# A change to a kernel

A Trainium2 kernel in raw Bass. Each change is traced through the code before it is run; then its result is given, and at the end why.

## The inputs

From the reference program:

~~~python
kernel_name = 'mk_recurrent_d2_jaxref_r4_34e7bc'
~~~

The reference program's inputs, by name, type and shape:

~~~text
L0_attn_x: float32 [1, 4096, 256]
L0_attn_log_A_real: float32 [256, 64]
L0_attn_A_imag: float32 [256, 64]
L0_attn_C_re: float32 [256, 64]
L0_attn_C_im: float32 [256, 64]
L0_attn_log_dt: float32 [256]
L0_attn_D: float32 [256]
L0_attn_ln_w: float32 [256]
L0_attn_ln_b: float32 [256]
L0_ffn_weight: float32 [256, 256]
L0_ffn_disha: float32 [64, 256]
L1_attn_Wqkv: float32 [256, 768]
L1_attn_Wo: float32 [256, 256]
L1_attn_conv_w: float32 [256, 7]
L1_ffn_Wg: float32 [256, 32]
L1_ffn_W1: float32 [32, 256, 128]
L1_ffn_W2: float32 [32, 128, 256]
L1_ffn_W3: float32 [32, 256, 128]
L1_ffn_Ws1: float32 [256, 256]
L1_ffn_Ws2: float32 [256, 256]
L1_ffn_Ws3: float32 [256, 256]
~~~

## The kernel

This version passes the check below. Parts that the changes do not touch are left out, as marked.

~~~python
from contextlib import ExitStack
import concourse.bass as bass
from concourse import mybir
F32 = mybir.dt.float32
BF16 = mybir.dt.bfloat16
I32 = mybir.dt.int32
U32 = mybir.dt.uint32
ALU = mybir.AluOpType
ACT = mybir.ActivationFunctionType
AX_X = mybir.AxisListType.X
P = 128
T, D = 4096, 256
NC = T // P
NST = 64
GH = 8
# ... lines 16 to 20 left out
NJ = T // P
NH, DH = 8, 32
NE, TOPK = 32, 4
HM, HS = 128, 256
CAP = 4 * T * TOPK // NE
GT = 256
NGR = T * TOPK // GT + NE
SLOTS = NGR * GT
SHIFTS = [64, 32, 16, 8, 4, 2, 1]
OFFSETS = [0] + [1 << i for i in range(12)]
RING = 4
KCONV = 7
LEAD = KCONV - 1
# ... lines 34 to 37 left out
        self.eng, self.sem, self.n = eng, sem, 0
# ... lines 39 to 42 left out
class Core:
# ... lines 44 to 50 left out
    def sb(self, name, shape, dt=F32):
        return self.stack.enter_context(self.nc.sbuf_tensor(name, shape, dt, side=self.side))
    def ps(self, name, shape, dt=F32):
        return self.stack.enter_context(self.nc.psum_tensor(name, shape, dt))
    def sem(self, name):
        Core.used.append(self.nc.alloc_semaphore(name=name))
        return Core.used[-1]
# ... lines 58 to 70 left out
def make_identity(pool, link, tile, base=0, step=-1):
    link(pool.memset(tile, 0.0))
    link(pool.affine_select(out=tile, in_=tile, compare_op=ALU.not_equal, fill=1.0, base=base,
                            pattern=[[step, P]], channel_multiplier=1))
# ... lines 75 to 79 left out
def stage_norm_gate0(nc, x, weight, disha, ident, anti, XN, G0, zero, xs_dram):
    KD = D // P
    with Core(nc) as k:
# ... lines 83 to 92 left out
        xT = [k.sb(f"a_xT{b}", [P, KD, P]) for b in range(2)]
        tp = [k.ps(f"a_tp{b}", [P, KD, P]) for b in range(2)]
        gp = [k.ps(f"a_gp{b}", [P, D]) for b in range(2)]
        wt = k.ps("a_wt", [P, KD, D])
        x_in = [k.sem(f"a_x_in{i}") for i in range(4)]
# ... lines 98 to 103 left out
        tp_ready, xT_ready = k.sem("a_tp_ready"), k.sem("a_xT_ready")
        gp_ready, g_ready = k.sem("a_gp_ready"), k.sem("a_g_ready")
        with nc.Block() as block:
# ... lines 107 to 153 left out
            def _(act):
# ... lines 155 to 160 left out
                def move(c, b):
                    act.wait_ge(tp_ready, c + 1)
                    act.copy(xT[b][:], tp[b][:]).then_inc(xT_ready, 1)
                def gate(c, b):
# ... lines 165 to 183 left out
                def transposes(c, b):
                    pe.wait_ge(xf_ready, c + 1)
                    for d in range(KD):
                        last = pe.transpose(tp[b][:, d, :], xf[b][:, d * P:(d + 1) * P], ident[:])
                    last.then_inc(tp_ready, 1)
# ... lines 189 to 210 left out
def stage_s4d_constants(nc, log_a_re, a_im, c_re, c_im, log_dt, ident, turns, DP, CMH, CML, MR, MRN, MI, WR, WQ,
                        zero, xs_dram):
    with Core(nc) as k:
# ... lines 214 to 218 left out
        tp = k.ps("b_tp", [P, 4, P])
# ... lines 220 to 336 left out
def stage_s4d_states(nc, turns, DP, CMH, CML, MR, MRN, MI, ident, anti, XN, KT, S, v_dram):
    KP = 7
    with Core(nc) as k:
# ... lines 340 to 346 left out
        V = [k.sb(f"c_v{b}", [P, 2, GH, P]) for b in range(2)]
# ... lines 348 to 365 left out
        def columns(a, g, n):
            return a[:, bass.ds(g * GH, GH)].unsqueeze(2).to_broadcast([P, GH, n])
# ... lines 368 to 375 left out
        with nc.Block() as block:
# ... lines 377 to 397 left out
                def step(g, b, at):
                    if at != NG - 1:
                        magnitudes(g + 1, 1 - b, at >= 1)
                    if at >= 2:
                        pool.wait_ge(v_stored[b], 8 * (g - b) if at == 2 else 8 * (NG - 2))
                        pool.wait_ge(kt_ready, g - 1)
                    pool.wait_ge(vh_ready, g + 1)
                    pool.tensor_tensor(VP[b][:, 1], V[b][:], VP[b][:, 0], ALU.subtract).then_inc(vl_ready, 1)
# ... lines 406 to 431 left out
                def step(g, b, at):
                    if at != NG - 1:
                        phase(g + 1, 1 - b)
                    ve.wait_ge(ea_ready, g + 1)
                    ve.wait_ge(trig_ready, g + 1)
                    if at >= 2:
                        ve.wait_ge(vl_ready, g - 1)
                    ve.tensor_tensor(V[b][:, 0, :, :], ea[b][:], co[b][:], ALU.mult).then_inc(v_half, 1)
                    ve.tensor_tensor(V[b][:, 1, :, :], ea[b][:], si[b][:], ALU.mult).then_inc(v_ready, 1)
                    if at >= 1:
                        add_to_states(g - 1, 1 - b)
# ... lines 443 to 462 left out
                def step(g, b, at):
                    act.wait_ge(v_ready, g + 1)
                    if at >= 2:
                        act.wait_ge(v_stored[b], 8 * (g - b) if at == 2 else 8 * (NG - 2))
                    act.copy(VP[b][:, 0], V[b][:]).then_inc(vh_ready, 1)
                    if at != NG - 1:
                        trig(g + 1, 1 - b, at >= 1)
                    if at >= 1:
                        act.wait_ge(bp_ready, g)
                    act.wait_ge(xp_ready, g + 1)
                    act.copy(xg[:], xp[:]).then_inc(xg_ready, 1)
                    act.wait_ge(vtp_ready, g + 1)
                    for q in range(4):
                        ins = act.copy(VT[:, q, :, :], vtp[:, q, :, :])
                    ins.then_inc(vt_ready, 1)
                    if at >= 1:
                        take_taps(g - 1)
# ... lines 480 to 494 left out
                def step(g, b, at):
                    pe.matmul(xp[:], anti[:], XN4[:, :, :, bass.ds(g * GH, GH)],
                              start=True, stop=True).then_inc(xp_ready, 1)
                    pe.wait_ge(v_ready, g + 1)
                    for m in range(2 * GH):
                        last = pe.transpose(vtp[:, m // 4, m % 4, :], V[b][:, m // GH, m % GH, :], ident[:])
                    last.then_inc(vtp_ready, 1)
                    if at >= 1:
                        taps(g - 1, 1 - b, at >= 2)
                    pe.wait_ge(xg_ready, g + 1)
                    pe.wait_ge(vt_ready, g + 1)
                    if at >= 2:
                        pe.wait_ge(s_ready, g - 1)
                    for m in range(2 * GH):
                        for q in range(2):
                            half = slice(q * NST, (q + 1) * NST)
                            last = pe.matmul(bp[b][half, m // GH, m % GH, :], VT[:, m // 4, m % 4, half],
                                             xg[:, :, q, m % GH], start=True, stop=True)
                    last.then_inc(bp_ready, 1)
# ... lines 514 to 517 left out
            def _(sp):
                def store(g, b, at):
                    sp.wait_ge(vl_ready, g + 1)
                    sp.dma_start(v_dram[g], VP[b][:].rearrange("p t r h l -> p (t r h l)")).then_inc(v_stored[b], 16)
# ... lines 522 to 524 left out
def stage_s4d_scan(nc, WR, WQ, S, KT, ident, kp_dram, zero, xs_dram):
    with Core(nc) as k:
# ... lines 527 to 529 left out
        link, zeroed, turned = k.sem("d_link"), k.sem("d_zeroed"), k.sem("d_turned")
# ... lines 531 to 533 left out
        with nc.Block() as block:
            @block.vector
            def _(ve):
# ... lines 537 to 539 left out
                with ve.Fori(1, NC - 1) as c:
                    before, here = S[:, c - 1, :, :], S[:, c, :, :]
# ... lines 542 to 577 left out
def stage_s4d_outputs(nc, S, XN, anti, v_dram, kp_dram, Y):
    with Core(nc) as k:
        V = [k.sb(f"e_v{b}", [P, 2, 2, GH, P], BF16) for b in range(2)]
# ... lines 581 to 598 left out
        with nc.Block() as block:
# ... lines 600 to 611 left out
                def step(g, b, first):
                    if not first:
                        act.wait_ge(yp_ready, g - 1)
                    act.wait_ge(xp_ready, g + 1)
                    act.copy(xg[b][:, 0], xp[b][:]).then_inc(xh_ready, 1)
                    act.copy(sg[b][:, 0], states_of(g)).then_inc(sh_ready, 1)
# ... lines 618 to 620 left out
                def step(g, b, first):
                    pool.wait_ge(sh_ready, g + 1)
                    pool.tensor_tensor(sg[b][:, 1], states_of(g), sg[b][:, 0], ALU.subtract).then_inc(sl_ready, 1)
                groups(pool, step)
            @block.tensor
            def _(pe):
# ... lines 627 to 630 left out
                def outputs(g, b, first):
                    pe.wait_ge(xl_ready, g + 1)
                    pe.wait_ge(sl_ready, g + 1)
                    pe.wait_ge(loaded[b], 24 * (g - b) + 48)
                    if not first:
                        pe.wait_ge(y_ready, g - 1)
                    for h in range(GH):
                        for q in range(2):
                            rows = slice(q * NST, (q + 1) * NST)
                            o = yp[b][q][:, h, :]
                            taps = tz[b][:, q, h, :].bitcast(BF16).rearrange("p (l t) -> p t l", t=2)
                            for n, (i, j) in enumerate(PARTS):
                                pe.matmul(o, taps[:, i, :], xg[b][:, j, :, q, h], start=(n == 0), stop=False)
                            for n, (r, i, j) in enumerate((r, i, j) for r in range(2) for i, j in PARTS):
                                last = pe.matmul(o[:, 1:NC], V[b][rows, i, r, h, :], sg[b][rows, j, h, r, 0:NC - 1],
                                                 start=False, stop=(n == 5))
                    last.then_inc(yp_ready, 1)
# ... lines 648 to 677 left out
def stage_mix0(nc, x, d_skip, ln_w, ln_b, w_qkv, w_gate, ws1, ws2, ws3, ident, XN, G0, Y, XT, WQKV, WG, WS, x1_dram,
               xn1_dram):
    BC = 4
    NBK = NC // BC
    DVE_SHARE = 2
    with Core(nc) as k:
# ... lines 684 to 689 left out
        x_in = [k.sem(f"f_x_in{b}") for b in range(2)]
# ... lines 691 to 696 left out
        tp = [k.ps(f"f_tp{b}", [P, D // P, 2 * P]) for b in range(2)]
# ... lines 698 to 705 left out
        def token_columns(i, half):
            first = (BC * i + 2 * half) * P // NJ
# ... lines 708 to 710 left out
        with nc.Block() as block:
            @block.sync
            def _(sp):
                for dst, src in ((d1, d_skip), (lw, ln_w), (lb, ln_b)):
                    sp.dma_start(dst[:], src.partition_broadcast(P)).then_inc(rows_in, 16)
                for b in range(2):
                    sp.dma_start(xr[b][:], dram_block(x[0], b)).then_inc(x_in[b], 16)
                sp.dma_start(WQKV[:], w_qkv.rearrange("(k p) n -> p k n", p=P)).then_inc(w_in, 16)
                sp.dma_start(WG[:], w_gate.rearrange("(k p) n -> p k n", p=P)).then_inc(w_in, 16)
                for dst, src in zip(WS, (ws1, ws3, ws2)):
                    sp.dma_start(dst[:], src.rearrange("(k p) n -> p k n", p=P)).then_inc(w_in, 16)
                with sp.Fori(1, NBK // 2) as i:
                    for b in range(2):
                        sp.wait_ge(x1_ready, 2 * i + b - 1)
                        sp.dma_start(xr[b][:], dram_block(x[0], 2 * i + b)).then_inc(x_in[b], 16)
# ... lines 726 to 740 left out
            def _(act):
# ... lines 742 to 757 left out
                for i in range(NBK + 1):
# ... lines 759 to 763 left out
                    if i:
                        act.wait_ge(tp_ready[1], i)
                        act.copy(token_columns(i - 1, 1), turned(1)).then_inc(xt_taken[1], 1)
# ... lines 767 to 783 left out
            def _(ve):
# ... lines 785 to 790 left out
                def scales(n):
                    ve.drain()
                    moments_to_scale(ve, link, stats, mean[:], rstd[:], tmp[:])
                    ve.sem_inc(var_ready, 1)
# ... lines 795 to 803 left out
                ve.sem_inc(scale_ready, 1)
                with ve.Fori(0, NBK // 2) as i:
                    for b in range(2):
# ... lines 807 to 813 left out
                        ve.wait_ge(x_in[b], 16 * i + 16)
# ... lines 815 to 818 left out
                ve.sem_inc(scale_ready, 1)
# ... lines 820 to 842 left out
def stage_projections_and_routing(nc, XT, WQKV, WG, WS, conv_w, xn1_dram, z_dram, conv_dram, xs_dram, Q, K, V, KVB,
                                  WK, SIDX, GIDX, EXP):
    KD = D // P
    JB = 4
    CB = 8
# ... lines 848 to 850 left out
    with Core(nc) as k:
        low = [k.sb(f"g_low{b}", [P, D]) for b in range(2)]
        fk = [k.sb(f"g_fk{b}", [P, D]) for b in range(2)]
        th = [k.sb(f"g_th{b}", [P, KD, P]) for b in range(2)]
        gate = [k.sb(f"g_gate{b}", [P, KD, P]) for b in range(2)]
# ... lines 856 to 862 left out
        E, A, B, OH, SL, PR = (K[:, n, :, :] for n in range(6))
# ... lines 864 to 866 left out
        mx, POS, KEPT = k.sb("h_mx", [P, NJ]), k.sb("h_pos", [P, NJ, TOPK]), k.sb("h_kept", [P, NJ, TOPK])
# ... lines 868 to 872 left out
        hp = [bank[n][:].rearrange("p (s m t) -> p s m t", s=2, m=KD) for n in range(2)]
# ... lines 874 to 884 left out
        th_ready, half_gate, gate_ready = (k.sem(f"g_{n}") for n in ("th_ready", "half_gate", "gate_ready"))
# ... lines 886 to 888 left out
        pl, vl, const_ready, blank = k.sem("h_pl"), k.sem("h_vl"), k.sem("h_const"), k.sem("g_blank")
        shifted, exped, tot_ready, cnt_ready = (k.sem(f"h_{n}") for n in ("shifted", "exped", "tot", "cnt"))
# ... lines 891 to 894 left out
        with nc.Block() as block:
            @block.sync
            def _(sp):
# ... lines 898 to 901 left out
                for j in range(NJ):
                    if j + RING < SENT_EARLY:
                        sp.wait_ge(sent[j % RING], 16 * TOPK * (j // RING + 1))
# ... lines 905 to 916 left out
            def _(pool):
# ... lines 918 to 923 left out
                link(pool.affine_select(out=tri[:], in_=ones[:], compare_op=ALU.is_ge, fill=0.0, base=-1,
                                        pattern=[[1, P]], channel_multiplier=-1))
                pool.sem_inc(const_ready, 1)
# ... lines 927 to 937 left out
                for b in range(RING):
                    pool.wait_ge(sent[b], 16 * TOPK * len(range(b, SENT_EARLY, RING)))
            @block.tensor
            def _(pe):
# ... lines 942 to 984 left out
                def shared(j):
                    b = j % 2
                    pe.wait_ge(gate_ready, j + 1)
# ... lines 988 to 992 left out
                for j in range(NJ):
# ... lines 994 to 1000 left out
                    if j >= 2:
                        pe.wait_ge(gate_ready, j - 1)
# ... lines 1003 to 1016 left out
            def _(act):
                act.preload_act_table(ACT.Exp)
                for j in range(NJ):
                    b = j % 2
                    act.wait_ge(qv_ready, j + 1)
                    act.copy(Q[:, :, j, :], by_head(qvp[b][:, 0:D])).then_inc(q_taken, 1)
                    act.copy(V[:, :, j, :], by_head(qvp[b][:, D:2 * D])).then_inc(v_taken, 1)
                    if j == 4:
                        act.wait_ge(shifted, 1)
                        act.activation(E[:], E[:], ACT.Exp).then_inc(exped, 1)
                for n in range(KD * TURNS):
                    m, i, b = n // TURNS, n % TURNS, n % 2
                    act.wait_ge(vt_ready, n + 1)
                    act.copy(VT[m][:, LEAD + JB * i:LEAD + JB * i + JB, :], vtp[b]).then_inc(vt_taken, 1)
                    if i == TURNS - 1:
                        act.wait_ge(vt_taken, n + 1)
                        act.copy(VT[m][:, 0:LEAD, 1:P], VT[m][:, NJ:NJ + LEAD, 0:P - 1]).then_inc(led, 1)
# ... lines 1034 to 1039 left out
                for j in range(NJ):
                    b = j % 2
                    act.wait_ge(k_ready, j + 1)
                    act.copy(K[:, :, j, :], by_head(kgp[b])).then_inc(k_taken, 1)
# ... lines 1044 to 1046 left out
                    if j >= 2:
                        act.wait_ge(gate_ready, j - 1)
                    act.activation(th[b][:], hp[b][:, 0, :, :], ACT.Tanh, scale=0.5).then_inc(th_ready, 1)
# ... lines 1050 to 1054 left out
            def _(ve):
# ... lines 1056 to 1071 left out
                ve.sem_inc(shifted, 1)
                ve.sem_inc(lg_taken, 1)
                ve.wait_ge(exped, 1)
                link(ve.tensor_reduce(mx[:], E[:], AX_X, ALU.add))
                link(ve.reciprocal(mx[:], mx[:]))
                tt(E[:], E[:], over_e(mx[:]), ALU.mult)
# ... lines 1078 to 1085 left out
                for n in range(TOPK):
# ... lines 1087 to 1093 left out
                while s < NJ:
# ... lines 1095 to 1098 left out
                ve.sem_inc(tot_ready, 1)
# ... lines 1100 to 1103 left out
                ve.sem_inc(cnt_taken, 1)
                ts(ng[:], ng[:], 1.0 / GT, (GT - 1.0) / GT - 0.5 + 0.5 / GT, ALU.mult, ALU.add)
# ... lines 1106 to 1108 left out
                while s < NE:
# ... lines 1110 to 1113 left out
                ts(d[:], d[:], float(GT), None, ALU.mult)
# ... lines 1115 to 1117 left out
                for n in range(TOPK):
                    tt(OH[:], over_j(ie[:]), over_e(IF[:, :, n]), ALU.is_equal)
                    tt(PR[:], OH[:], SL[:], ALU.mult)
                    link(ve.tensor_reduce(POS[:, :, n], PR[:], AX_X, ALU.add))
                link(ve.tensor_copy(SIDX[:], POS[:]))
                ve.sem_inc(routed, 1)
                ts(KEPT[:], POS[:], float(SLOTS), None, ALU.is_lt)
                tt(WK[:], M8[:, :, 0:TOPK], KEPT[:], ALU.mult)
                tt(POS[:], POS[:], KEPT[:], ALU.mult)
                link(ve.tensor_copy(GIDX[:], POS[:]))
                tt(G1[:], c[:].unsqueeze(1).to_broadcast([P, NGR, NE]), ig[:].unsqueeze(2).to_broadcast([P, NGR, NE]),
# ... lines 1129 to 1132 left out
                ve.sem_inc(settled, 1)
                ve.wait_ge(cw_in, 16)
                taps = [(n, o) for n in range(KD * NCB) for o in range(KCONV)]
                def tap(n, o):
# ... lines 1137 to 1142 left out
                    lo = LEAD + CB * i - o
                    v, w = VT[m][:, lo:lo + CB, :], cw[:, m, KCONV - 1 - o:KCONV - o]
# ... lines 1145 to 1150 left out
                def gates(j):
                    b = j % 2
                    ve.wait_ge(th_ready, j + 1)
                    ve.scalar_tensor_tensor(th[b][:], th[b][:], 1.0, hp[b][:, 0, :, :], ALU.add, ALU.mult
                                            ).then_inc(half_gate, 1)
                    ve.wait_ge(half_gate, j + 1)
                    if j >= 2:
                        ve.wait_ge(z_ready, j - 1)
                    ve.tensor_tensor(gate[b][:], th[b][:], hp[b][:, 1, :, :], ALU.mult).then_inc(gate_ready, 1)
                done = 0
                for j in range(NJ):
                    b = j % 2
                    kj = K[:, :, j, :]
# ... lines 1164 to 1169 left out
                        tap(n, o)
                    done = upto
                    ve.wait_ge(ex_ready, j + 1)
                    if j >= 2:
                        ve.wait_ge(kv_done, j - 1)
                    ve.scalar_tensor_tensor(by_head(fk[b][:]), kj, 0.0, by_head(low[b][:]), ALU.max, ALU.add
                                            ).then_inc(fk_ready, 1)
                    if j >= 1:
                        gates(j - 1)
                gates(NJ - 1)
                ve.wait_ge(kv_done, NJ)
                ve.wait_ge(blank, 1)
                for h in range(NH):
                    m, q = h // 4, slice(DH * (h % 4), DH * (h % 4) + DH)
                    ve.tensor_copy(KVB[q, m, q], kv[m][q, q])
                    ve.tensor_copy(KVB[q, m, P + h % 4:P + h % 4 + 1], kv[m][q, P:P + 1])
# ... lines 1186 to 1202 stand in the diff
        xT = [k.sb(f"j_xT{b}", [P, KD, GT]) for b in range(2)]
# ... lines 1204 to 1245 stand in the diff
                def load_tokens(g, b, first):
                    if not first:
                        sp.wait_ge(tp_ready, g - 1)
                    sp.dma_start(xs[b][:], xs_dram[bass.ds(g * GT, GT), :].rearrange("(t p) d -> p t d", p=P)
                                 ).then_inc(x_in[b], 16)
                def load_weights(g, r, first):
                    b = r % 2
                    e = sp.value_load(EXP[0:1, bass.ds(g, 1)], min_val=0, max_val=NE - 1)
                    if first < 2:
                        sp.wait_ge(h_ready, g - 1)
                    for i, w in enumerate((w1, w3)):
                        sp.dma_start(WA[b][:, i, :, :], w[bass.ds(e, 1)].rearrange("e (k p) n -> p (e k) n", p=P)
                                     ).then_inc(wa_in[b], 16)
                    if first < 1:
                        sp.wait_ge(o_ready, g - RING + 1)
                    sp.dma_start(WB[r][:], w2[bass.ds(e, 1)].rearrange("e p n -> p (e n)")).then_inc(wb_in[r], 16)
                for n, j in enumerate(range(SENT_EARLY, NJ)):
                    if n >= RING:
                        sp.wait_ge(sent[n % RING], 16 * TOPK * (n // RING))
                    sp.dma_start(xr[n % RING], token_rows(xn1_dram, j)).then_inc(row_in[n % RING], 16)
                sp.wait_ge(scattered, 1)
                load_tokens(0, 0, True)
                load_tokens(1, 1, True)
                for g in range(RING):
                    load_weights(g, g, 2 if g < 2 else 1)
                    load_tokens(g + 2, g % 2, False)
                with sp.Fori(1, NGR // RING - 1) as i:
                    for r in range(RING):
                        load_weights(RING * i + r, r, 0)
                        load_tokens(RING * i + r + 2, r % 2, False)
                for g in range(NGR - RING, NGR):
                    load_weights(g, g % RING, 0)
                    if g + 2 < NGR:
# ... lines 1279 to 1336 stand in the diff
                        act.wait_ge(gate_ready, g - 1)
                    act.activation(th[g % 2][:], hp[g % 2][:, 0, :], ACT.Silu).then_inc(th_ready, 1)
                def move_out(g):
# ... lines 1340 to 1381 stand in the diff
                                            base=-o, pattern=[[1, NJ]], channel_multiplier=NJ))
# ... lines 1383 to 1445 stand in the diff
    with Core(nc) as k:
        wo = k.sb("m_wo", [P, KD, D])
        two, ring = range(2), range(RING)
        xr = [k.sb(f"m_xn{b}", [P, D]) for b in ring]
        x1 = [k.sb(f"m_x1{b}", [P, D]) for b in ring]
        zr = [k.sb(f"m_z{b}", [P, D]) for b in ring]
        cT = [k.sb(f"m_cT{b}", [P, KD, P]) for b in ring]
        ix = [k.sb(f"m_ix{b}", [P, TOPK], U32) for b in ring]
        gt = [k.sb(f"m_gt{b}", [P, TOPK, D]) for b in ring]
        ex = [k.sb(f"m_ex{b}", [P, D]) for b in two]
        fq = [k.sb(f"m_fq{b}", [P, D]) for b in two]
        fqT = [k.sb(f"m_fqT{b}", [P, KD, P]) for b in two]
        rz = [k.sb(f"m_rz{b}", [P, KD, 4]) for b in two]
        hs = [k.sb(f"m_h{b}", [P, D]) for b in two]
        hT = [k.sb(f"m_hT{b}", [P, KD, P]) for b in two]
        s1 = [k.sb(f"m_s1{b}", [P, D]) for b in two]
        th = [k.sb(f"m_th{b}", [P, D]) for b in two]
        res = [k.sb(f"m_res{b}", [P, D]) for b in two]
        qp = [k.ps(f"m_qp{b}", [P, KD, P]) for b in two]
        lp = [k.ps(f"m_lp{b}", [P, KD, LW]) for b in two]
        hp = [k.ps(f"m_hp{b}", [P, KD, P]) for b in two]
        ap = [k.ps(f"m_ap{b}", [P, D]) for b in two]
        wo_in, cT_in = k.sem("m_wo_in"), [k.sem(f"m_cT_in{b}") for b in ring]
        rows_in, got = [k.sem(f"m_rows_in{b}") for b in ring], [k.sem(f"m_got{b}") for b in ring]
        ix_ready, vl, stored = k.sem("m_ix_ready"), k.sem("m_vl"), [k.sem(f"m_stored{b}") for b in two]
        min_ready, ex_ready, fq_ready, qp_ready = (k.sem(f"m_{n}_ready") for n in ("min", "ex", "fq", "qp"))
        fqT_ready, lp_ready, hs_ready, hp_ready = (k.sem(f"m_{n}_ready") for n in ("fqT", "lp", "hs", "hp"))
        hT_ready, ap_ready, f_ready, th_ready = (k.sem(f"m_{n}_ready") for n in ("hT", "ap", "f", "th"))
        res_ready = k.sem("m_res_ready")
        waited = k.sem("m_waited")
        def heads(a, j):
            return a[:, :, bass.ds(j, 1), :].rearrange("p h a d -> p h (a d)")
        def steps(eng, step):
# ... lines 1479 to 1482 left out
            with eng.Fori(1, NJ // RING - 1) as i:
# ... lines 1484 to 1487 left out
        def by_head(a):
            return a[:].rearrange("p (h d) -> p h d", h=NH)
        with nc.Block() as block:
            @block.sync
            def _(sp):
                sp.dma_start(wo[:], w_o.rearrange("(k p) n -> p k n", p=P)).then_inc(wo_in, 16)
                def store(j, b):
                    sp.dma_start(token_rows(out[0], j), res[b][:]).then_inc(stored[b], 16)
                def load(j, r, first):
                    if not first:
                        sp.wait_ge(res_ready, j - RING + 1)
                        store(j - RING, r % 2)
                    for dst, src in ((zr, z_dram), (xr, xn1_dram), (x1, x1_dram)):
                        sp.dma_start(dst[r][:], token_rows(src, j)).then_inc(rows_in[r], 16)
                    sp.dma_start(cT[r][:], conv_dram[:, :, bass.ds(j, 1), :].rearrange("c m a p -> c m (a p)")
                                 ).then_inc(cT_in[r], 16)
                by_rings(sp, NJ, load)
                for j in range(NJ - RING, NJ):
                    sp.wait_ge(res_ready, j + 1)
                    store(j, j % 2)
# ... lines 1508 to 1510 left out
            def _(pool):
                def step(j, b, first):
                    if not first:
                        pool.wait_ge(got[b], 4 * TOPK * (j - b))
                        pool.sem_inc(waited, 1)
                        pool.wait_ge(f_ready, j - RING + 1)
                        pool.sem_inc(waited, 1)
                    pool.tensor_copy(ix[b][:], GIDX[:, bass.ds(j, 1), :].rearrange("p a n -> p (a n)")
                                     ).then_inc(ix_ready, 1)
                    pool.wait_ge(ix_ready, j + 1)
                    pool.sem_inc(waited, 1)
                    for n in range(TOPK):
                        pool.indirect_dma_start(gt[b][:, n, :], None, o_dram,
                                                bass.IndirectOffsetOnAxis(ix[b][:, n:n + 1], 0)).then_inc(got[b], 16)
                by_rings(pool, NJ, step)
            @block.tensor
            def _(pe):
                pe.wait_ge(wo_in, 16)
                def product(j, r, part, first):
                    b = r % 2
                    for d in range(KD):
                        last = pe.matmul(ap[b][:], part[:, d, :], wo[:, d, :], start=(first and d == 0),
                                         stop=(not first and d == KD - 1))
                    return last
                def step(j, r, has):
                    b, r1 = r % 2, (r - 1) % RING
                    if has(0):
                        pe.wait_ge(fq_ready, j + 1)
                        for d in range(KD):
                            last = pe.transpose(qp[b][:, d, :], fq[b][:, d * P:(d + 1) * P], ident[:])
# ... lines 1541 to 1560 left out
            def _(act):
# ... lines 1562 to 1565 left out
                def step(j, r, has):
                    b = r % 2
                    if has(0):
                        act.wait_ge(qp_ready, j + 1)
                        act.copy(fqT[b][:], qp[b][:]).then_inc(fqT_ready, 1)
                    if has(1):
                        act.wait_ge(f_ready, j)
                        act.activation(th[1 - b][:], zr[(r - 1) % RING][:], ACT.Tanh, scale=0.5).then_inc(th_ready, 1)
                        act.wait_ge(hp_ready, j)
                        act.copy(hT[1 - b][:], hp[1 - b][:]).then_inc(hT_ready, 1)
                    if has(-1):
                        exp(j + 1, 1 - b)
# ... lines 1578 to 1580 left out
            def _(ve):
                PER_STEP = (TOPK - 1) + 4 + 3
                place = [0, 0]
                def link(ins):
                    place[1] += 1
                    ins.then_inc(vl, 1)
                    return place[1]
                def need(n):
                    ve.wait_ge(vl, place[0] + n)
                def low(j, b):
                    ve.tensor_scalar(by_head(ex[b]), heads(Q, j), 0.0, None, ALU.min).then_inc(min_ready, 1)
                def step(j, r, has):
# ... lines 1593 to 1611 left out
                    if has(1):
# ... lines 1613 to 1615 left out
                        ve.wait_ge(got[r1], 4 * TOPK * (j - 1 - r1) + 16 * TOPK)
# ... lines 1617 to 1627 left out
                        ve.tensor_tensor(by_head(h), heads(K, j - 1), by_head(h), ALU.add).then_inc(hs_ready, 1)
                        need(z2)
                        expert(TOPK - 1).then_inc(f_ready, 1)
                    if has(2):
                        ve.wait_ge(th_ready, j - 1)
                        gate = link(ve.scalar_tensor_tensor(th[b][:], th[b][:], 1.0, zr[r2][:], ALU.add, ALU.mult))
# ... lines 1634 to 1637 left out
                    if has(2):
# ... lines 1639 to 1643 left out
                        ve.tensor_tensor(res[b][:], th[b][:], x1[r2][:], ALU.add).then_inc(res_ready, 1)
# ... lines 1645 to 1648 left out
def gated_s4d_then_ripple_moe(nc, x, log_a_re, a_im, c_re, c_im, log_dt, d_skip, ln_w, ln_b, ffn_w, disha,
# ... lines 1650 to 1656 left out
    xs_dram = nc.dram_tensor("slots_in", (SLOTS, D), F32, kind="Internal").ap()
    o_dram = nc.dram_tensor("slots_out", (SLOTS, D), F32, kind="Internal").ap()
    Core.used = []
    with Core(nc) as k:
        ident = k.sb("ident", [P, P])
        with Core(nc) as l0:
# ... lines 1663 to 1665 left out
            late = Core(nc, "right")
            with Core(nc) as s4d:
                held = Core(nc, "right")
                S = held.sb("S", [P, NC, 2, P])
# ... lines 1670 to 1690 left out
        with Core(nc) as l1:
            WK = l1.sb("WK", [P, NJ, TOPK])
            SIDX, GIDX = l1.sb("SIDX", [P, NJ, TOPK], U32), l1.sb("GIDX", [P, NJ, TOPK], U32)
            EXP = l1.sb("EXP", [P, NGR], I32)
            KVB = l1.sb("KVB", [P, 2, P + 4])
            Q, K, V = (l1.sb(n, [P, NH, NJ, DH]) for n in "QKV")
# ... lines 1697 to 1707 left out
def kernel(**inputs):
# ... lines 1709 to 1714 left out
    for name in _INS:
        a = _np.ascontiguousarray(inputs[name])
        arrays[f"in_{name}_dram"] = a
        args.append(nc.dram_tensor(f"in_{name}_dram", a.shape, _mybir.dt.from_np(a.dtype), kind="ExternalInput").ap())
    for i, (shape, dtype) in enumerate(_OUTS):
        dt = _mybir.dt.from_np(_np.dtype(dtype))
        args.append(nc.dram_tensor(f"out_{i}_dram", shape, dt, kind="ExternalOutput").ap())
# ... lines 1722 to 1724 left out
~~~

## The check

Each version is built for the chip and then run in the instruction-level simulator with its race detector on. The run must end, and the outputs must be finite and agree with the reference within bounds. A version can fail by a data race, a semaphore race, a deadlock, NaN or inf, wrong values, a read of memory that it has not written, or a refusal by the build. The simulator fills memory that was never written with NaN and refuses most reads of bytes that still belong to an earlier tile.

## Change 1, to the kernel above

~~~diff
--- before.py
+++ after.py
@@ -1186,17 +1186,34 @@
 def stage_experts_and_attention(nc, w1, w2, w3, xn1_dram, xs_dram, o_dram, ident, SIDX, EXP, Q, K, V):
     KD = D // P
     NO = len(OFFSETS)
+    ORDER = [32, 0, 64, 1, 128, 2, 256, 4, 512, 8, 1024, 16, 2048]
     STEPS = 2 * NO
-    FIRST = 70
-    BEFORE = 3
+    NEAR = OFFSETS.index(NJ)
+    HALF = NJ // 2
+    NSLOT = 3
+    NPR = 6
+    LEAD_T, LEAD_X, LEAD_H, LEAD_S = 6, 4, 3, 2
     SCALE = float(DH) ** -0.5
+    def elapsed(t):
+        h, s = t // STEPS, t % STEPS
+        return 54.0 * h + (2.5 * s if s <= NO else 2.5 * NO + 5.0 + 1.25 * (s - NO))
+    START, END = 75.0, elapsed(STEPS * NH - 1)
     def gates_after(t):
-        return min(NGR, max(0, -(-(t + 1 - FIRST) * NGR // (STEPS * NH - FIRST))))
+        return min(NGR, max(0, 1 + int((elapsed(t) - START) * NGR / (END - START)))) if elapsed(t) >= START else 0
+    gate_step = [next(t for t in range(STEPS * NH) if gates_after(t) > g or t == STEPS * NH - 1) for g in range(NGR)]
+    def groups_at(t):
+        return [g for g in range(NGR) if gate_step[g] == t]
+    def half_step(n):
+        u = n // 2
+        return STEPS * (u // 14) + NO * (u // 7 % 2) + 2 * (u % 7)
+    HALVES = 2 * 14 * NH
     with Core(nc) as k:
-        KC, VC = (k.sb(n, [P, len(SHIFTS), NJ, DH]) for n in ("j_kc", "j_vc"))
+        PR = [k.sb(f"j_pr{i}", [P, NJ, DH]) for i in range(NPR)]
         prod, acc = k.sb("j_prod", [P, NJ, DH]), k.sb("j_acc", [P, NJ, DH])
-        SC, MASK = k.sb("j_sc", [P, NO, NJ]), k.sb("j_mask", [P, NO, NJ])
-        mx = k.sb("j_mx", [P, NJ])
+        wrap = [k.sb(f"j_wrap{i}", [P, HALF, DH]) for i in range(2)]
+        SH = k.sb("j_sh", [P, len(SHIFTS), P])
+        MASK, mx = k.sb("j_mask", [P, NO, NJ]), k.sb("j_mx", [P, NJ])
+        far = k.sb("j_far", [P, NO - NEAR, NJ])
         WA = [k.sb(f"j_wa{b}", [P, 2, KD, HM]) for b in range(2)]
         WB = [k.sb(f"j_wb{r}", [P, D]) for r in range(RING)]
         xs = [k.sb(f"j_xs{b}", [P, 2, D]) for b in range(2)]
@@ -1204,42 +1221,24 @@
         th = [k.sb(f"j_th{b}", [P, GT]) for b in range(2)]
         gate = [k.sb(f"j_gate{b}", [P, GT]) for b in range(2)]
         ob = [k.sb(f"j_ob{b}", [P, 2, D]) for b in range(2)]
-        tp = [k.ps(f"j_tp{b}", [P, KD, GT]) for b in range(2)]
+        tp, op = k.ps("j_tp", [P, KD, GT]), k.ps("j_op", [P, 2, D])
         hp = [k.ps(f"j_hp{b}", [P, 2, GT]) for b in range(2)]
-        op = [k.ps(f"j_op{b}", [P, 2, D]) for b in range(2)]
+        slot = [k.ps(f"j_slot{i}", [P, HALF, DH]) for i in range(NSLOT)]
+        SC = k.ps("j_sc", [P, NO, NJ])
         wa_in, x_in = ([k.sem(f"j_{n}_in{b}") for b in range(2)] for n in ("wa", "x"))
         wb_in = [k.sem(f"j_wb_in{r}") for r in range(RING)]
         tp_ready, xT_ready, h_ready, th_ready = (k.sem(f"j_{n}_ready") for n in ("tp", "xT", "h", "th"))
         gate_ready, o_ready, ob_ready = (k.sem(f"j_{n}") for n in ("gated", "o", "ob"))
         stored = [k.sem(f"j_stored{b}") for b in range(2)]
-        pl, vl, masked = (k.sem(f"j_{n}") for n in ("pl", "vl", "masked"))
-        k_in, v_in = k.sem("j_k_in"), k.sem("j_v_in")
-        k_late, v_late = k.sem("j_k_late"), k.sem("j_v_late")
-        shifted, exped, summed = (k.sem(f"j_{n}") for n in ("shifted", "exped", "summed"))
+        pl, vl, masked, movable = (k.sem(f"j_{n}") for n in ("pl", "vl", "masked", "movable"))
+        moved, taken, wrapped = (k.sem(f"j_{n}") for n in ("moved", "taken", "wrapped"))
+        shifted, exped, weighed, folded = (k.sem(f"j_{n}") for n in ("shifted", "exped", "weighed", "folded"))
         ring = range(RING)
         xr = [ob[b // 2][:, b % 2, :] for b in ring]
         row_in = [k.sem(f"j_row_in{b}") for b in ring]
         sent, scattered = [k.sem(f"j_sent{b}") for b in ring], k.sem("j_scattered")
-        def head(a, h):
-            return a[:, h, :, :]
-        def back(copies, a, h, o):
-            if o == 0:
-                return [(slice(0, NJ), head(a, h))]
-            if o < NJ:
-                return [(slice(0, o), copies[:, SHIFTS.index(1), NJ - o:NJ, :]),
-                        (slice(o, NJ), head(a, h)[:, 0:NJ - o, :])]
-            return [(slice(0, NJ), copies[:, SHIFTS.index(o // NJ), :, :])]
-        def pieces(m):
-            whole = (P - m) // 16 * 16
-            return [(lo, hi) for lo, hi in ((0, whole), (whole, P - m)) if hi > lo]
-        COPIED = 16 * sum(len(pieces(m)) for m in SHIFTS)
-        WRAPPED = 16 * len(SHIFTS)
-        def shifted_copies(eng, dst, src, h, sem):
-            for i, m in enumerate(SHIFTS):
-                for lo, hi in pieces(m):
-                    eng.dma_start(dst[m + lo:m + hi, i, :, :], head(src, h)[lo:hi]).then_inc(sem, 16)
-                if h == 0:
-                    eng.dma_start(dst[0:m, i, :, :], head(src, h)[P - m:P]).then_inc(sem, 16)
+        def columns(hf):
+            return slice(HALF * hf, HALF * hf + HALF)
         with nc.Block() as block:
             @block.sync
             def _(sp):
@@ -1279,58 +1278,74 @@
                         load_tokens(g + 2, g % 2, False)
             @block.tensor
             def _(pe):
-                def transposes(g, b):
-                    pe.wait_ge(x_in[b], 8 * (g - b) + 16)
+                def transposes(g):
+                    b = g % 2
+                    pe.wait_ge(x_in[b], 16 * (g // 2) + 16)
+                    if g >= 1:
+                        pe.wait_ge(xT_ready, g)
                     for t in range(2):
                         for d in range(KD):
-                            last = pe.transpose(tp[b][:, d, t * P:(t + 1) * P], xs[b][:, t, d * P:(d + 1) * P],
-                                                ident[:])
+                            last = pe.transpose(tp[:, d, t * P:(t + 1) * P], xs[b][:, t, d * P:(d + 1) * P], ident[:])
                     last.then_inc(tp_ready, 1)
-                def hidden(g, b):
+                def hidden(g):
+                    b = g % 2
                     pe.wait_ge(xT_ready, g + 1)
-                    pe.wait_ge(wa_in[b], 16 * (g - b) + 32)
+                    pe.wait_ge(wa_in[b], 32 * (g // 2) + 32)
+                    if g >= 2:
+                        pe.wait_ge(gate_ready, g - 1)
                     for i in range(2):
                         for d in range(KD):
                             last = pe.matmul(hp[b][:, i, :], WA[b][:, i, d, :], xT[b][:, d, :],
                                              start=(d == 0), stop=(d == KD - 1))
                     last.then_inc(h_ready, 1)
-                def outputs(g, r, first):
-                    b = r % 2
+                def outputs(g):
+                    r, b = g % RING, g % 2
                     pe.wait_ge(gate_ready, g + 1)
-                    pe.wait_ge(wb_in[r], 16 // RING * (g - r) + 16)
-                    if not first:
-                        pe.wait_ge(ob_ready, g - 1)
+                    pe.wait_ge(wb_in[r], 16 * (g // RING) + 16)
+                    if g >= 1:
+                        pe.wait_ge(ob_ready, g)
                     for t in range(2):
-                        last = pe.matmul(op[b][:, t, :], gate[b][:, t * P:(t + 1) * P], WB[r][:],
-                                         start=True, stop=True)
+                        last = pe.matmul(op[:, t, :], gate[b][:, t * P:(t + 1) * P], WB[r][:], start=True, stop=True)
                     last.then_inc(o_ready, 1)
-                def step(g, r, first):
-                    transposes(g + 2, r % 2)
-                    hidden(g + 1, 1 - r % 2)
-                    outputs(g, r, first)
-                transposes(0, 0)
-                transposes(1, 1)
-                hidden(0, 0)
-                for g in range(RING):
-                    step(g, g, g < 2)
-                with pe.Fori(1, NGR // RING - 1) as i:
-                    for r in range(RING):
-                        step(RING * i + r, r, False)
-                for g in (NGR - 4, NGR - 3):
-                    step(g, g % RING, False)
-                hidden(NGR - 1, 1)
-                for g in (NGR - 2, NGR - 1):
-                    outputs(g, g % RING, False)
+                def move(n):
+                    u, hf = n // 2, n % 2
+                    h, src, i = u // 14, (K, V)[u // 7 % 2], u % 7
+                    if n >= NSLOT:
+                        pe.wait_ge(taken, n - NSLOT + 1)
+                        before = n - NSLOT
+                        if before % 14 == 1:
+                            pe.wait_ge(wrapped, before // 14 + 1)
+                    pe.matmul(slot[n % NSLOT][:], SH[:, SHIFTS.index(1 << i), :], src[:, h, columns(hf), :],
+                              start=True, stop=True).then_inc(moved, 1)
+                pe.wait_ge(movable, 1)
+                n = 0
+                while n < NSLOT:
+                    move(n)
+                    n += 1
+                for t in range(STEPS * NH + LEAD_T):
+                    while n < HALVES and half_step(n - NSLOT) < t:
+                        move(n)
+                        n += 1
+                    for g in groups_at(t - 1):
+                        outputs(g)
+                    for g in groups_at(t + LEAD_H):
+                        hidden(g)
+                    for g in groups_at(t + LEAD_T):
+                        transposes(g)
             @block.scalar
             def _(act):
                 def exponentials(h):
                     act.wait_ge(shifted, h + 1)
                     act.activation(SC[:], SC[:], ACT.Exp, scale=SCALE).then_inc(exped, 1)
+                def keep_wrap(h, which):
+                    n = 28 * h + 14 * which + 1
+                    act.wait_ge(taken, n + 1)
+                    act.copy(wrap[which][:], slot[n % NSLOT][:]).then_inc(wrapped, 1)
                 def move_xT(g):
                     act.wait_ge(tp_ready, g + 1)
                     if g >= 2:
                         act.wait_ge(h_ready, g - 1)
-                    act.copy(xT[g % 2][:], tp[g % 2][:]).then_inc(xT_ready, 1)
+                    act.copy(xT[g % 2][:], tp[:]).then_inc(xT_ready, 1)
                 def silu(g):
                     act.wait_ge(h_ready, g + 1)
                     if g >= 2:
@@ -1340,42 +1355,36 @@
                     act.wait_ge(o_ready, g + 1)
                     if g >= 2:
                         act.wait_ge(stored[g % 2], 16 * (g // 2))
-                    act.copy(ob[g % 2][:], op[g % 2][:]).then_inc(ob_ready, 1)
+                    act.copy(ob[g % 2][:], op[:]).then_inc(ob_ready, 1)
                 def store(g):
                     act.wait_ge(ob_ready, g + 1)
                     act.dma_start(o_dram[g * GT:(g + 1) * GT, :].rearrange("(t p) d -> p t d", p=P), ob[g % 2][:]
                                   ).then_inc(stored[g % 2], 16)
                 act.preload_act_table(ACT.Exp)
-                shifted_copies(act, KC, K, 0, k_in)
-                shifted_copies(act, VC, V, 0, v_in)
-                for h in range(BEFORE):
-                    exponentials(h)
-                    if h + 1 < BEFORE:
-                        shifted_copies(act, KC, K, h + 1, k_in)
-                        act.wait_ge(summed, h + 1)
-                        shifted_copies(act, VC, V, h + 1, v_in)
-                act.preload_act_table(ACT.Silu)
-                move_xT(0)
-                move_xT(1)
-                silu(0)
-                later = BEFORE
-                for g in range(NGR):
-                    if g + 2 < NGR:
-                        move_xT(g + 2)
-                    if g:
-                        store(g - 1)
-                    if g + 1 < NGR:
-                        silu(g + 1)
-                    move_out(g)
-                    if later < NH and g == gates_after(STEPS * later + NO - 1) - 2:
-                        exponentials(later)
-                        later += 1
-                store(NGR - 1)
+                for t in range(STEPS * NH + LEAD_T):
+                    h, s = (t - 1) // STEPS, (t - 1) % STEPS
+                    if h < NH and s % NO == 0 and t >= 1:
+                        keep_wrap(h, s // NO)
+                    if h < NH and s == NO - 1 and t >= 1:
+                        exponentials(h)
+                    for g in groups_at(t - 2):
+                        move_out(g)
+                    for g in groups_at(t + LEAD_S):
+                        silu(g)
+                    for g in groups_at(t - 3):
+                        store(g)
+                    for g in groups_at(t + LEAD_X):
+                        move_xT(g)
                 for b in range(2):
                     act.wait_ge(stored[b], 8 * NGR)
             @block.gpsimd
             def _(pool):
                 link = Chain(pool, pl)
+                link(pool.memset(SH[:], 0.0))
+                for i, m in enumerate(SHIFTS):
+                    link(pool.affine_select(out=SH[:, i, :], in_=SH[:, i, :], compare_op=ALU.not_equal, fill=1.0,
+                                            base=-m, pattern=[[1, P]], channel_multiplier=-1))
+                pool.sem_inc(movable, 1)
                 link(pool.memset(MASK[:], 0.0))
                 for s, o in enumerate(OFFSETS):
                     link(pool.affine_select(out=MASK[:, s, :], in_=MASK[:, s, :], compare_op=ALU.is_ge, fill=-FAR,
@@ -1383,63 +1392,87 @@
                 pool.sem_inc(masked, 1)
                 for n, j in enumerate(range(SENT_EARLY, NJ)):
                     pool.wait_ge(row_in[n % RING], 16 * (n // RING) + 16)
-                    for slot in range(TOPK):
-                        pool.indirect_dma_start(xs_dram, bass.IndirectOffsetOnAxis(SIDX[:, j, slot:slot + 1], 0),
+                    for i in range(TOPK):
+                        pool.indirect_dma_start(xs_dram, bass.IndirectOffsetOnAxis(SIDX[:, j, i:i + 1], 0),
                                                 xr[n % RING], None, bounds_check=SLOTS - 1, oob_is_err=False
                                                 ).then_inc(sent[n % RING], 16)
                 for b in ring:
                     pool.wait_ge(sent[b], 16 * TOPK * len(range(SENT_EARLY + b, NJ, RING)))
                 pool.sem_inc(scattered, 1)
-                for h in range(BEFORE, NH):
-                    pool.wait_ge(shifted, h)
-                    shifted_copies(pool, KC, K, h, k_late)
-                    pool.wait_ge(summed, h)
-                    shifted_copies(pool, VC, V, h, v_late)
+                for h in range(NH):
+                    for i in range(1, NO):
+                        n = NO * h + i
+                        pool.wait_ge(weighed, n + 1)
+                        if i > 1:
+                            pool.wait_ge(folded, (NO - 1) * h + i - 1)
+                        first = PR[(n - 1) % NPR] if i == 1 else acc
+                        dst = K[:, h, :, :] if i == NO - 1 else acc[:]
+                        pool.tensor_tensor(dst, first[:], PR[n % NPR][:], ALU.add).then_inc(folded, 1)
             @block.vector
             def _(ve):
                 link = Chain(ve, vl)
-                def gated(g):
-                    ve.wait_ge(th_ready, g + 1)
-                    if g >= 2:
-                        ve.wait_ge(o_ready, g - 1)
-                    ve.tensor_tensor(gate[g % 2][:], th[g % 2][:], hp[g % 2][:, 1, :], ALU.mult
-                                     ).then_inc(gate_ready, 1)
                 def gates(t):
-                    for g in range(gates_after(t - 1), gates_after(t)):
-                        gated(g)
+                    for g in groups_at(t):
+                        ve.wait_ge(th_ready, g + 1)
+                        if g >= 2:
+                            ve.wait_ge(o_ready, g - 1)
+                        ve.tensor_tensor(gate[g % 2][:], th[g % 2][:], hp[g % 2][:, 1, :], ALU.mult
+                                         ).then_inc(gate_ready, 1)
                 def every(count):
                     return mx[:].unsqueeze(1).to_broadcast([P, count, NJ])
-                def copies(early, late, h):
-                    if h < BEFORE:
-                        ve.wait_ge(early, COPIED * (h + 1) + WRAPPED)
-                    else:
-                        ve.wait_ge(late, COPIED * (h - BEFORE + 1))
+                def back(a, h, which, o):
+                    if o == 0:
+                        return [(slice(0, NJ), a[:, h, :, :])]
+                    return [(slice(0, o), wrap[which][:, HALF - o:HALF, :]), (slice(o, NJ), a[:, h, 0:NJ - o, :])]
                 by_token = SC[:].rearrange("p s j -> p j s")
                 ve.wait_ge(masked, 1)
                 for h in range(NH):
-                    copies(k_in, k_late, h)
-                    for s, o in enumerate(OFFSETS):
-                        for js, ks in back(KC, K, h, o):
-                            link(ve.tensor_tensor(prod[:, js, :], head(Q, h)[:, js, :], ks, ALU.mult))
+                    for pos, o in enumerate(ORDER):
+                        s, q = OFFSETS.index(o), Q[:, h, :, :]
+                        if o >= NJ:
+                            for hf in range(2):
+                                n = 28 * h + pos + hf
+                                ve.wait_ge(moved, n + 1)
+                                ve.tensor_tensor(prod[:, columns(hf), :], q[:, columns(hf), :], slot[n % NSLOT][:],
+                                                 ALU.mult).then_inc(taken, 1)
+                            ve.wait_ge(taken, 28 * h + pos + 2)
+                        else:
+                            if o == 1:
+                                ve.wait_ge(wrapped, 2 * h + 1)
+                            for js, ks in back(K, h, 0, o):
+                                link(ve.tensor_tensor(prod[:, js, :], q[:, js, :], ks, ALU.mult))
                         link(ve.tensor_reduce(SC[:, s, :], prod[:], AX_X, ALU.add))
-                        gates(STEPS * h + s)
+                        gates(STEPS * h + pos)
                     link(ve.tensor_tensor(SC[:], SC[:], MASK[:], ALU.add))
                     link(ve.tensor_reduce(mx[:], by_token, AX_X, ALU.max))
                     ve.tensor_tensor(SC[:], SC[:], every(NO), ALU.subtract).then_inc(shifted, 1)
                     ve.wait_ge(exped, h + 1)
                     link(ve.tensor_reduce(mx[:], by_token, AX_X, ALU.add))
                     link(ve.reciprocal(mx[:], mx[:]))
-                    link(ve.tensor_tensor(SC[:], SC[:], every(NO), ALU.mult))
-                    copies(v_in, v_late, h)
-                    for s, o in enumerate(OFFSETS):
-                        w = SC[:, s, :].unsqueeze(2).to_broadcast([P, NJ, DH])
-                        for js, src in back(VC, V, h, o):
-                            link(ve.tensor_tensor((prod if s else acc)[:, js, :], src, w[:, js, :], ALU.mult))
-                        if s:
-                            dst = head(K, h) if s == NO - 1 else acc[:]
-                            link(ve.tensor_tensor(dst, acc[:], prod[:], ALU.add))
-                        gates(STEPS * h + NO + s)
-                    ve.sem_inc(summed, 1)
+                    link(ve.tensor_tensor(SC[:, 0:NEAR, :], SC[:, 0:NEAR, :], every(NEAR), ALU.mult))
+                    link(ve.tensor_tensor(far[:], SC[:, NEAR:NO, :], every(NO - NEAR), ALU.mult))
+                    for pos, o in enumerate(ORDER):
+                        i = NO * h + pos
+                        if i >= NPR:
+                            old = i - NPR
+                            ve.wait_ge(folded, (NO - 1) * (old // NO) + max(1, old % NO))
+                        w = far[:, OFFSETS.index(o) - NEAR, :] if o >= NJ else SC[:, OFFSETS.index(o), :]
+                        w = w.unsqueeze(2).to_broadcast([P, NJ, DH])
+                        dst = PR[i % NPR]
+                        if o >= NJ:
+                            for hf in range(2):
+                                n = 28 * h + 14 + pos + hf
+                                ve.wait_ge(moved, n + 1)
+                                ve.tensor_tensor(dst[:, columns(hf), :], slot[n % NSLOT][:], w[:, columns(hf), :],
+                                                 ALU.mult).then_inc(taken, 1)
+                            ve.wait_ge(taken, 28 * h + 14 + pos + 2)
+                        else:
+                            if o == 1:
+                                ve.wait_ge(wrapped, 2 * h + 2)
+                            for js, src in back(V, h, 1, o):
+                                link(ve.tensor_tensor(dst[:, js, :], src, w[:, js, :], ALU.mult))
+                        ve.sem_inc(weighed, 1)
+                        gates(STEPS * h + NO + pos)
 def stage_mix1(nc, w_o, xn1_dram, x1_dram, z_dram, o_dram, conv_dram, ident, Q, K, KVB, WK, GIDX, out):
     KD = D // P
     LW = P + 4
~~~

### Trace

1. Diff, hunk by hunk.
 - Constants: ORDER, NEAR, HALF, NSLOT=3, NPR=6, the leads, `elapsed`, `gate_step` and `half_step` are new, and the return of `gates_after` changes.
 - Buffers: KC and VC go. PR (6), wrap, SH and far come in SBUF. tp and op become single. slot (3) and SC come in PSUM.
 - Semaphores: movable, moved, taken, wrapped, weighed and folded are new. summed and the k/v ones go.
 - PE: unrolled over t, with `move`, outputs, hidden and transposes.
 - ACT: unrolled over t, with keep_wrap, exponentials, move_out, silu, store and move_xT.
 - Pool: builds SH, and later folds PR into acc and K.
 - DVE: follows ORDER, reads slot, wrap and far, and writes PR.

2. Space. PSUM: tp 2*256*4 = 2048 B, op 2048, hp two of 2048, slot three of 16*32*4 = 2048, SC 13*32*4 = 1664. That is 1+1+2+3+1 = 8 banks, exactly the eight of the PSUM page. SBUF: KC and VC gave back 2*7*4096 = 57344 B; PR takes 24576, wrap 4096, SH 3584 and far 896. It shrinks.

3. Operands. Does any DVE instruction take two PSUM tensors? Scores: q (SBUF) with slot (PSUM). Mask: SC with MASK. Far weights: slot (PSUM) with far (SBUF). Near weights: V or wrap (SBUF) with SC (PSUM). There is always at most one. Pool touches acc, PR, K, SH and MASK, all in SBUF. The matmul output is 512 fp32, one bank. These are legal.

4. Does the shift move the right way? `base=-m, pattern=[[1, P]], channel_multiplier=-1` fills 1 where j = p+m, so out[q] = src[q-m], with zeros for q < m. MASK covers those tokens. NEAR = 6. ORDER puts offset 32<<i at pos 2i, so n = 28h+pos+hf matches `u = n // 2` and `i = u % 7`; V adds 14. wrap holds half 1 of shift 1; columns HALF-o..HALF are tokens 32-o..32. Values agree.

5. Slot reuse. `move(n)` waits `taken` n-2, and for before%14 == 1 it also waits `wrapped` before//14+1. Example: n=4, before=1, wrapped >= 1, given by keep_wrap(0,0), which itself waits taken >= 2. PE overwrites only after both readers. Closed.

6. PR reuse. At i=6, old=0, folded >= max(1,0)=1, which is the fold reading PR[0] and PR[1]. At i=13, old=7, folded >= 7. At i=19, old=6 of head 0, also i//13=1; old=13 gives 12+1. These counts match the fold that reads each PR.

7. acc at a head boundary: Pool's i=1 writes acc without a wait on the previous head's last fold, which reads acc. Each Q7 core keeps its own partitions in both instructions, and by the GPSIMD page a hazard arises when a different core's partitions are involved. How the detector treats a same-core write after read is not shown. It would be met only in head 1, at weighed >= 15, that is after step 40.

8. Now the schedule, since all engines are unrolled on one clock t and wait on each other. The values of gates_after use END-START = 430.5-75 = 355.5 (elapsed(207) = 378+32.5+5+15). For head 1, with base 54:
 - s=9: 76.5, 1+0 = 1; gate 0 at t=35.
 - s=10: 79, 1+1 = 2; gate 1 at t=36.
 - s=11: 81.5, 1+1 = 2.
 - s=12: 84, 9*96/355.5 = 2.43, 3; gate 2 at t=38.
 - s=13: 86.5, 1104/355.5 = 3.1, 4; gate 3 at t=39.
 - s=14: 92.75, 1704/355.5 = 4.79, 5; gate 4 at t=40.
 - s=15: 94, 1824/355.5 = 5.13, 6; gate 5 at t=41.

9. Can PE's hidden(g) wait on a gate that itself needs later PE work? `hidden` is issued at `groups_at(t + LEAD_H)`, so hidden(5) stands in PE iteration 38. It has `if g >= 2: pe.wait_ge(gate_ready, g - 1)`, so it needs gate_ready >= 4, that is gates 0 to 3. Gate 3 is issued by DVE in `gates(STEPS * h + NO + pos)` with h=1, pos=0: step 39, after that step's products.

10. What does DVE step 39 need? It is V's pos 0, o=32. For hf=1: n = 28+14+0+1 = 43, `ve.wait_ge(moved, n + 1)`, moved >= 44, so move(43). When does PE issue move(43)? The loop is `while n < HALVES and half_step(n - NSLOT) < t`. half_step(40): u=20, 26*1 + 13*(20//7%2 = 0) + 2*(20%7 = 6) = 38. 38 < 38 is false at t=38, so move(43) comes only in iteration 39. Move(42) does come earlier: half_step(39), u=19, gives 36. After iteration 38's moves, moved can reach 43 only.

11. Does anything else raise gate_ready to 4 first? Only DVE's `gates` increments it, once per group in step order: 0, 1 and 2 by step 38 give 3. Does anything else raise `moved`? Only `move` does, on PE, which is in program order behind hidden(5)'s wait. So PE iteration 38 waits for DVE step 39, and DVE step 39 waits for PE iteration 39. The cycle has no timing freedom: the constants fix it.

12. Is that point reached? hidden(3) in iteration 36 needs gate_ready >= 2, gate 1 at step 36. DVE step 36 is K's pos 10, with halves n=38 and 39. half_step(36): u=18, 26+8 = 34, so move(39) is out by iteration 35. Reachable. hidden(4) in iteration 37 needs gate 2 at step 38, pos 12, halves 40 and 41: half_step(38), u=19, is 36 < 37, so move(41) is issued in iteration 37 ahead of hidden. This passes. Then hidden(5) is the first to close a cycle.

13. ACT beside it: silu(4) in iteration 38 waits gate_ready >= 3, gate 2 at step 38, which comes. exponentials(1) in iteration 39 is first in its iteration. ACT is not what blocks first, and cannot release either side.

14. Weighing. Layout, operand rules, slot and PR counts hold. The acc reuse in head 1 is only a possibility and lies past the stall. The certain finding is the PE/DVE cycle around gate 3 and move(43), so the forecast is a deadlock.

Verdict before the run: it deadlocks (chance of passing: 4 in 100).

### Result

The version deadlocked.

~~~text
DeadlockException: Deadlock detected!
simulate(): machine quiescent with 23 timeline(s) still parked — deadlock:
  Core 0: PE waits for DVE, DVE waits for PE.
  The program has branches, so an instruction said to be still to come may never run.
  Core 0: PE is stuck at I-7163 (Matmult, kernel.py:1298): j_gated (Sem158) is 3 and must be >= 4. DVE I-11081 (TensorTensor, kernel.py:1419) would add 1, but comes 3 instructions after I-11076, where DVE is stuck; 92 more instructions would add to it.
  Core 0: DVE is stuck at I-11076 (TensorTensor, kernel.py:1466): j_moved (Sem167) is 43 and must be >= 44. PE I-7174 (Matmult, kernel.py:1318) would add 1, but comes 9 instructions after I-7163, where PE is stuck; 180 more instructions would add to it.
  Core 0: SP is stuck at I-6873 (DMACopy, kernel.py:1260): j_o (Sem159) is 2 and must be >= 3. PE I-7181 (Matmult, kernel.py:1308) would a
~~~

## Trying a fix

Steps 9 to 11 found it: hidden(5) wants j_gated 4 (has 3) at line 1298, DVE wants j_moved 44 (has 43). Fixed leads overrun the two hp buffers; single tp and op have the same slip. Repair: place PE and ACT work between gates g-1 and g.

~~~diff
--- before.py
+++ after.py
@@ -1193,5 +1193,5 @@
     NSLOT = 3
     NPR = 6
-    LEAD_T, LEAD_X, LEAD_H, LEAD_S = 6, 4, 3, 2
+    LEAD_T = 6
     SCALE = float(DH) ** -0.5
     def elapsed(t):
@@ -1204,4 +1204,10 @@
     def groups_at(t):
         return [g for g in range(NGR) if gate_step[g] == t]
+    def round_step(g):
+        if g < 1:
+            return gate_step[0] + g * LEAD_T // 2
+        return min(gate_step[g - 1] + 1, gate_step[min(g, NGR - 1)])
+    def rounds_at(t):
+        return [g for g in range(-2, NGR + 1) if round_step(g) == t]
     def half_step(n):
         u = n // 2
@@ -1327,10 +1333,11 @@
                         move(n)
                         n += 1
-                    for g in groups_at(t - 1):
-                        outputs(g)
-                    for g in groups_at(t + LEAD_H):
-                        hidden(g)
-                    for g in groups_at(t + LEAD_T):
-                        transposes(g)
+                    for g in rounds_at(t):
+                        if g >= 1:
+                            outputs(g - 1)
+                        if 0 <= g + 1 < NGR:
+                            hidden(g + 1)
+                        if g + 2 < NGR:
+                            transposes(g + 2)
             @block.scalar
             def _(act):
@@ -1368,12 +1375,13 @@
                     if h < NH and s == NO - 1 and t >= 1:
                         exponentials(h)
-                    for g in groups_at(t - 2):
-                        move_out(g)
-                    for g in groups_at(t + LEAD_S):
-                        silu(g)
-                    for g in groups_at(t - 3):
-                        store(g)
-                    for g in groups_at(t + LEAD_X):
-                        move_xT(g)
+                    for g in rounds_at(t):
+                        if g >= 1:
+                            move_out(g - 1)
+                        if 0 <= g + 1 < NGR:
+                            silu(g + 1)
+                        if g >= 1:
+                            store(g - 1)
+                        if g + 2 < NGR:
+                            move_xT(g + 2)
                 for b in range(2):
                     act.wait_ge(stored[b], 8 * NGR)
~~~

Round g holds outputs(g-1), hidden(g+1) and transposes(g+2), with ACT's matching work, and needs only gates up to g-1, which lie in steps no later than its iteration. The moves of that iteration come first, so every wait points backwards, SP's loads included. No buffer or count changes. The risk is a second fault that the deadlock hid, such as the reuse of acc on Pool at a head boundary. Chance of passing: 80 in 100.

The patched version failed with a data race.

~~~text
RaceCondition: Single-core race (core 0)
WRITE(j_acc) without proper synchronization with prior op READ(j_acc) which is Pool instruction #376, but this WRITE is only synchronized with Pool instructions through #375.
Prior Instruction I-10542 :  PL TensorTensor wait:S[j_folded]>=11 out=[dt.float32@K_set:[[8192, 128], [1, 1024]]] in=[dt.float32@j_acc_set:[[1024, 128], [1, 1024]], dt.float32@j_pr0_set:[[1024, 128], [1, 1024]]] op=AluOpType.add  update:S[j_folded]++1
Current Instruction I-10544 :  PL TensorTensor wait:S[j_weighed]>=15 out=[dt.float32@j_acc_set:[[1024, 128], [1, 1024]]] in=[dt.float32@j_pr1_set:[[1024, 128], [1, 1024]], dt.float32@j_pr2_set:[[1024, 128], [1, 1024]]] op=AluOpType.add  update:S[j_folded]++1
~~~

### A second try, on top of the first

The run shows that the first fault is gone: the stall at j_gated and j_moved no longer stops the simulation, and a race it hid now shows. Instruction I-10542, Pool instruction #376, is head 0's last fold: it waits j_folded >= 11, reads j_acc and PR[0], and writes K. I-10544 is head 1's first fold: it waits only j_weighed >= 15, adds PR[1] and PR[2], and writes j_acc. Its synchronization covers Pool instructions only through #375, because `if i > 1:` skips the wait at i = 1. Step 7 of the trace named this reuse as a possibility. A repair can wait for the twelfth fold of each earlier head: (NO - 1) * h + i - 1 gives 12 for h = 1, i = 1. The wait is needed on Pool, where j_acc is written.

~~~diff
--- before.py
+++ after.py
@@ -1412,5 +1412,5 @@
                         n = NO * h + i
                         pool.wait_ge(weighed, n + 1)
-                        if i > 1:
+                        if h or i > 1:
                             pool.wait_ge(folded, (NO - 1) * h + i - 1)
                         first = PR[(n - 1) % NPR] if i == 1 else acc
~~~

At every head boundary the count equals the folds already issued, so the wait orders the write of j_acc after the last read and depends only on earlier Pool work: it cannot deadlock. The PR counts already match their folds, and K is overwritten only after all its readers. A further race later in the stage, or wrong values, could still be hidden. Chance of passing: 85 in 100.

The patched version passed the check.

The passing run confirms that both the deadlock and the race on `acc` are gone; the patched version was not run on a chip. The last patch cures the race by adding exactly the missing wait, and gives up overlap between Pool cores at a head boundary. The first patch gives up part of the leads: `transposes(5)` moves from PE iteration 35 to 39. The `acc` order could also come from DVE waiting for the last fold of the earlier head before the `ve.sem_inc(weighed, 1)` that the next head's first fold waits for, so the second try's "The wait is needed on Pool" is too strict.

## Why change 1 failed

Each engine takes its instructions in program order, so a wait is satisfiable only if its increment needs nothing that stands behind that wait; the deadlock message counts how many instructions each missing increment comes after a stuck one. Before the change PE gave DVE `hp` and `o_ready` for the gates but no shifted K or V: the shifted copies came by DMA.

The second rule comes from the race message: a Pool write after an earlier Pool read of the same tile is checked for a wait, and program order alone is not accepted. Before the change `acc` belonged to DVE, whose writes and reads of it went through `link`. By the Trainium skill's GPSIMD Engine Reference a core finishes its share of one instruction before it starts the next, and both folds give each core the same partitions, so a chip may not need this wait.

The wait of the second patch is a real one that makes the order; it silences no check. On the deadlock a chip would hang too (not run): the Trainium skill's Debugging Trainium Hangs names unsatisfiable semaphore waits as a cause.

The trace in hindsight. Steps 8 to 12 decided it; the counts hold on a recount. Step 6 is false in "At i=19, old=6 of head 0": i - NPR is 13 there, the first product of head 1, needing folded >= 12 + 1 = 13, while old=6 belongs to i=12. Its conclusion stands. Step 8's "all engines are unrolled on one clock t" holds for PE, ACT and DVE only: SP loops with `Fori`, and Pool goes by head and fold. Step 7's doubt about `acc` could not be settled by the first run, which stalled in DVE step 39, before weighed 15 in step 40. The first try's run settled it: the detector reports a same-core write after read as a race. Step 7's "only in head 1" is too narrow, since every later head repeats the pattern, and its "after step 40" is loose, since weighed 15 is raised within step 40.

To carry over. Whenever engines wait on each other, check for each wait that its increment's own prerequisites, through every engine they pass, are not issued later on the waiting engine; with fixed leads on a shared step clock look above all where work bunches into consecutive steps, as gates 2 to 5 do here. Then check the first pass of each inner loop, from the second outer pass on, for a wait that its guard skips, because a deadlock hides every race behind it.
